# A change to a kernel

A Trainium2 kernel in Tile for eight cores. Each change is traced through the code before it is run; then its result is given, and at the end why.

## The inputs

From the reference program:

~~~python
kernel_name = 'mk_adj_resnorm_d1_adj_r2_c05e53'
_drawn_inputs = setup_float32
def setup_float32(seed: int=0):
    np.random.seed(seed)
    _w = jnp.asarray
    def _rec_inputs():
        import jax
        import jax.numpy as jnp
        _gk = jax.random.key(0)
        x = -0.0004039 + 1 * jax.random.normal(jax.random.fold_in(_gk, 1), (32, 256, 384), jnp.float32)
        _a = jax.random.bernoulli(jax.random.fold_in(_gk, 2), 0.03125, (32, 256, 256))
        _af = _a.astype(jnp.float32)
        adj = _af
        return (x, adj)
    x, adj = _rec_inputs()
    def _L0_gnn_setup():
        import jax, jax.numpy as jnp
        import numpy as np
        B, L, H = (8, 1024, 384)
        LN_EPS = 1e-12
        key = jax.random.key(0)
        ks = jax.random.split(key, 10)
        hidden_state = jax.random.normal(ks[0], (B, L, H), dtype=jnp.float32)
        adjacency = jax.random.randint(ks[1], (B, L, L), 0, 2).astype(jnp.float32)
        bound = 1.0 / np.sqrt(H)
        W_left = jax.random.normal(ks[2], (H, H), dtype=jnp.float32) * np.sqrt(2.0 / (H + H))
        b_left = jax.random.uniform(ks[3], (H,), minval=-bound, maxval=bound, dtype=jnp.float32)
        W_self = jax.random.normal(ks[4], (H, H), dtype=jnp.float32) * np.sqrt(2.0 / (H + H))
        b_self = jax.random.uniform(ks[5], (H,), minval=-bound, maxval=bound, dtype=jnp.float32)
        W_right = jax.random.normal(ks[6], (H, H), dtype=jnp.float32) * np.sqrt(2.0 / (H + H))
        b_right = jax.random.uniform(ks[7], (H,), minval=-bound, maxval=bound, dtype=jnp.float32)
        gamma = jnp.ones((H,), dtype=jnp.float32)
        beta = jnp.zeros((H,), dtype=jnp.float32)
        return {'hidden_state': hidden_state, 'adjacency': adjacency, 'W_left': W_left, 'b_left': b_left, 'W_self': W_self, 'b_self': b_self, 'W_right': W_right, 'b_right': b_right, 'gamma': gamma, 'beta': beta}
    _L0_gnn_all = _L0_gnn_setup()
    _L0_gnn_in = {k: v for k, v in _L0_gnn_all.items() if k in ('W_left', 'b_left', 'W_self', 'b_self', 'W_right', 'b_right', 'gamma', 'beta')}
    del _L0_gnn_all
    return {'x': x, 'adj': adj, 'L0_gnn_W_left': _L0_gnn_in['W_left'], 'L0_gnn_b_left': _L0_gnn_in['b_left'], 'L0_gnn_W_self': _L0_gnn_in['W_self'], 'L0_gnn_b_self': _L0_gnn_in['b_self'], 'L0_gnn_W_right': _L0_gnn_in['W_right'], 'L0_gnn_b_right': _L0_gnn_in['b_right'], 'L0_gnn_gamma': _L0_gnn_in['gamma'], 'L0_gnn_beta': _L0_gnn_in['beta']}
def setup_float32(seed=0):
    import zlib
    import numpy as np
    out = dict(_drawn_inputs(seed))
    spreads = {'L0_gnn_gamma': (1.0, 0.2), 'L0_gnn_beta': (0.0, 0.1)}
    factors = {'L0_gnn_b_self': 8.0}
    for name, (base, spread) in spreads.items():
        noise = np.random.default_rng([zlib.crc32(name.encode()), seed]).standard_normal(out[name].shape)
        drawn = base * np.exp(spread * noise) if base else spread * noise
        out[name] = jnp.asarray(drawn.astype(out[name].dtype))
    for name, factor in factors.items():
        out[name] = (out[name] * factor).astype(out[name].dtype)
    return out
def setup_inputs():
    return {k: jnp.asarray(v).astype(jnp.bfloat16) for k, v in setup_float32(0).items()}
~~~

## The kernel

This version passes the check below.

~~~python
import numpy as np
from concourse import bass, mybir
from concourse.libnrt import PhysicalAddress, get_dma_mask_from_physical, logical_to_physical_core_id
from concourse.masks import make_identity
ACT = mybir.ActivationFunctionType
ALU = mybir.AluOpType
AX = mybir.AxisListType
BF = mybir.dt.bfloat16
F32 = mybir.dt.float32
NAMES = ("left", "self", "right")
G, L, H, KT = 4, 256, 384, 3
def input_shard_spec():
    cores = ("core_a", "core_b", "hbm")
    return {"x": (cores, None, None), "adj": (cores, None, None)}
def kernel(tc, ins, outs):
    nc = tc.nc
    x, adj, out = ins["x"], ins["adj"], outs[0]
    W = [ins["L0_gnn_W_" + n] for n in NAMES]
    b = [ins["L0_gnn_b_" + n] for n in NAMES]
    scale = float(1.0 / np.sqrt(np.float32(H)))
    with (
        tc.tile_pool(name="sb", bufs=1) as sb,
        tc.tile_pool(name="tp", bufs=2, space=bass.MemoryType.PSUM) as tpp,
        tc.tile_pool(name="up", bufs=1, space=bass.MemoryType.PSUM) as upp,
        tc.tile_pool(name="pj", bufs=3, space=bass.MemoryType.PSUM) as pjp,
        tc.tile_pool(name="cx", bufs=1, space=bass.MemoryType.PSUM) as cxp,
    ):
        T = lambda shape, dt, name: sb.tile(shape, dt, name=name)
        xs = [T([128, 2, H], BF, f"x{g}") for g in range(G)]
        ads = [T([128, 2, L], BF, f"a{g}") for g in range(G)]
        ws = [T([128, KT, H], BF, f"w{j}") for j in range(3)]
        braw = T([128, 3, H], BF, "braw")
        bb = T([128, 3, H], BF, "bb")
        gam = T([128, H], BF, "gam")
        bet = T([128, H], BF, "bet")
        def load_x(g):
            nc.sync.dma_start(out=xs[g][:], in_=x[g].rearrange("(t p) d -> p t d", p=128))
        def load_a(g):
            nc.sync.dma_start(out=ads[g][:], in_=adj[g].rearrange("(t p) d -> p t d", p=128))
        nc.scalar.preload_act_table_set("natural_log_exp_and_others")
        ones = T([128, 128], BF, "ones")
        nc.vector.memset(ones[:], 1.0 / 128.0)
        ctr = T([128, 1], BF, "ctr")
        nc.vector.memset(ctr[:], -1.0 / H)
        c = [cxp.tile([128, 512], F32, name=f"c{lt}") for lt in range(2)]
        def load_w(j):
            nc.sync.dma_start(out=ws[j][:], in_=W[j].rearrange("(t p) d -> p t d", p=128))
        load_x(0)
        load_w(0)
        for j in range(3):
            nc.sync.dma_start(out=braw[:, j, :], in_=b[j][:].unsqueeze(0).broadcast_to([128, H]))
        load_w(1)
        load_w(2)
        load_a(0)
        load_x(1)
        nc.sync.dma_start(out=gam[:], in_=ins["L0_gnn_gamma"][:].unsqueeze(0).broadcast_to([128, H]))
        load_a(1)
        nc.sync.dma_start(out=bet[:], in_=ins["L0_gnn_beta"][:].unsqueeze(0).broadcast_to([128, H]))
        for g in range(2, G):
            load_x(g)
            load_a(g)
        def warm(n):
            for _ in range(n):
                nc.tensor.matmul(c[0][:, 0:128], lhsT=ones[:], rhs=ones[:], start=True, stop=True)
        ident = T([128, 128], BF, "ident")
        make_identity(nc, ident[:])
        msk = T([128, 3, 128], BF, "msk")
        nc.gpsimd.memset(msk[:], 1.0)
        nc.gpsimd.affine_select(out=msk[:, 0, :], in_=msk[:, 0, :], compare_op=ALU.is_gt, fill=0.0,
                                base=0, pattern=[[-1, 128]], channel_multiplier=1)
        nc.gpsimd.tensor_copy(msk[:, 1, :], ident[:])
        nc.gpsimd.affine_select(out=msk[:, 2, :], in_=msk[:, 2, :], compare_op=ALU.is_gt, fill=0.0,
                                base=0, pattern=[[1, 128]], channel_multiplier=-1)
        eps5 = T([128, 1], F32, "eps5")
        nc.gpsimd.memset(eps5[:], 1e-5)
        V = [T([128, 2, 3, 386], BF, f"v{g}") for g in range(G)]
        for g in range(G):
            nc.gpsimd.memset(V[g][:, :, :, 384:386], 1.0)
        bx = [T([128, 2, H], BF, f"bx{g}") for g in range(G)]
        def beta_x(g):
            nc.gpsimd.tensor_tensor(out=bx[g][:], in0=xs[g][:], in1=bet[:].unsqueeze(1).broadcast_to([128, 2, H]), op=ALU.add)
        wT = [T([128, KT, H], BF, f"wt{j}") for j in range(3)]
        junk = T([128, 2, H], BF, "junk")
        bsum = T([128, 3], F32, "bsum")
        wmean = T([128, 9], F32, "wmean")
        def biases():
            for j in range(3):
                nc.scalar.activation(junk[:, j % 2, :], braw[:, j, :], ACT.Identity, accum_out=bsum[:, j:j + 1])
        def biases_apply():
            nc.gpsimd.tensor_scalar(out=bsum[:], in0=bsum[:], scalar1=-1.0 / H, scalar2=None, op0=ALU.mult)
            for j in range(3):
                nc.gpsimd.tensor_scalar(out=bb[:, j, :], in0=braw[:, j, :], scalar1=bsum[:, j:j + 1], scalar2=None, op0=ALU.add)
        def weight_means(j):
            ps = tpp.tile([128, KT], F32, name="psm", tag="tp")
            for dt in range(KT):
                for et in range(KT):
                    nc.tensor.matmul(ps[:, dt:dt + 1], lhsT=ws[j][:, et, dt * 128:(dt + 1) * 128], rhs=ctr[:],
                                     start=dt == 0 and et == 0, stop=et == KT - 1, skip_group_check=True)
            nc.vector.tensor_copy(wmean[:, j * KT:(j + 1) * KT], ps[:])
        cb = [ci[:].bitcast(BF) for ci in c]
        def weights(j, act):
            for dt in range(KT):
                if j == 0:
                    ps = pjp.tile([128, H], BF, name="ps", tag="pj")[:]
                elif dt < 2:
                    ps = cb[dt][:, 0:H]
                else:
                    ps = tpp.tile([128, H], BF, name="ps", tag="tp")[:]
                k = j * KT + dt
                for et in range(KT):
                    nc.tensor.transpose(ps[:, et * 128:(et + 1) * 128], ws[j][:, et, dt * 128:(dt + 1) * 128], ident[:])
                if dt in act:
                    nc.scalar.activation(wT[j][:, dt, :], ps, ACT.Identity, bias=wmean[:, k:k + 1])
                else:
                    nc.vector.tensor_scalar(out=wT[j][:, dt, :], in0=ps, scalar1=wmean[:, k:k + 1], scalar2=None, op0=ALU.add)
        res = [T([128, 2, H], BF, f"res{g}") for g in range(G)]
        recv = T([128, G, 8, 2, H], BF, "recv")
        xT = [T([128, KT, L], BF, f"xT{g}") for g in range(G)]
        dl = [T([128, 2, L], BF, f"dl{g}") for g in range(G)]
        Z = [T([128, 2], F32, f"z{g}") for g in range(G)]
        def transpose_x(g):
            ps = tpp.tile([128, KT, L], BF, name="psx", tag="tp")
            for dt in range(KT):
                for t in range(2):
                    nc.tensor.transpose(ps[:, dt, t * 128:(t + 1) * 128], xs[g][:, t, dt * 128:(dt + 1) * 128], ident[:])
            if g == 0:
                nc.scalar.copy(xT[g][:, 0], ps[:, 0])
                nc.vector.tensor_copy(xT[g][:, 1:3], ps[:, 1:3])
            else:
                nc.scalar.copy(xT[g][:], ps[:])
        def scores(g):
            u = upp.tile([128, 2, L], F32, name="u")
            for lt in range(2):
                for dt in range(KT):
                    nc.tensor.matmul(u[:, lt, :], lhsT=xT[g][:, dt, lt * 128:(lt + 1) * 128], rhs=xT[g][:, dt, :],
                                     start=dt == 0 and lt == 0, stop=dt == KT - 1, skip_group_check=True)
            return u
        nmx = [T([128, 2], F32, f"nmx{g}") for g in range(G)]
        nms = [T([128, 2], F32, f"nms{g}") for g in range(G)]
        p = [T([128, 2, L], BF, f"p{g}") for g in range(G)]
        def row_max(g, u):
            nc.vector.tensor_reduce(out=nmx[g][:], in_=u[:], axis=AX.X, op=ALU.max, negate=True)
        def scale_max(g):
            nc.vector.tensor_scalar(out=nms[g][:], in0=nmx[g][:], scalar1=scale, scalar2=None, op0=ALU.mult)
        def exps(g, u):
            for lt in range(2):
                nc.scalar.activation(p[g][:, lt, :], u[:, lt, :], ACT.Exp, scale=scale, bias=nms[g][:, lt:lt + 1], accum_out=Z[g][:, lt:lt + 1])
        def delta(g):
            eng = nc.vector if g == 0 else nc.gpsimd
            eng.tensor_tensor(out=dl[g][:], in0=p[g][:], in1=ads[g][:], op=ALU.mult)
        def project(g, t, j, dve):
            pj = pjp.tile([128, H], F32, name="pj", tag="pj")
            for dt in range(KT):
                nc.tensor.matmul(pj[:], lhsT=xT[g][:, dt, t * 128:(t + 1) * 128], rhs=wT[j][:, dt, :],
                                 start=dt == 0, stop=dve and dt == KT - 1)
            if dve:
                nc.vector.tensor_tensor(out=V[g][:, t, j, 0:H], in0=pj[:], in1=bb[:, j, :], op=ALU.add)
            else:
                nc.tensor.matmul(pj[:], lhsT=ones[:], rhs=bb[:, j, :], start=False, stop=True)
                nc.scalar.copy(V[g][:, t, j, 0:H], pj[:])
        dd = [T([128, 2, 3, 128], BF, f"dd{g}") for g in range(G)]
        do = [T([128, 2, 128], BF, f"do{g}") for g in range(G)]
        def transpose_delta(g):
            ps = tpp.tile([128, 2, 2, 128], BF, name="psd", tag="tp")
            for mt in range(2):
                for lt in range(2):
                    nc.tensor.transpose(ps[:, mt, lt, :], dl[g][:, lt, mt * 128:(mt + 1) * 128], ident[:])
            flat = ps[:].rearrange("p a b c -> p (a b) c")
            nc.vector.tensor_tensor(out=dd[g][:], in0=flat[:, 0:4:3, :].unsqueeze(2).broadcast_to([128, 2, 3, 128]),
                                    in1=msk[:].unsqueeze(1).broadcast_to([128, 2, 3, 128]), op=ALU.mult)
            nc.scalar.copy(do[g][:], flat[:, 1:3, :])
        def aggregate(g, lt):
            terms = [(dd[g][:, lt, j, :], lt, j) for j in range(3)]
            terms.append((do[g][:, 1, :], 1, 0) if lt == 0 else (do[g][:, 0, :], 0, 2))
            for i, (lhsT, mt, j) in enumerate(terms):
                nc.tensor.matmul(c[lt][:, 0:385], lhsT=lhsT, rhs=V[g][:, mt, j, 0:385], start=i == 0, stop=i == 3)
        S2 = lambda name: [T([128, 2], F32, f"{name}{g}") for g in range(G)]
        ssq, sp, sq, v, lv, a, l2, r2, nb = (S2(k) for k in ("ssq", "sp", "sq", "vr", "lv", "a", "l2", "r2", "nb"))
        mw = [T([128, 2, 2], F32, f"mw{g}") for g in range(G)]
        tt = [T([128, 2, H], BF, f"tt{g}") for g in range(G)]
        y = [T([128, 2, H], BF, f"y{g}") for g in range(G)]
        def squares(g, lt, dve=False):
            if dve:
                nc.vector.scalar_tensor_tensor(out=junk[:, lt, :], in0=c[lt][:, 0:H], scalar=1.0, in1=c[lt][:, 0:H],
                                               op0=ALU.mult, op1=ALU.mult, accum_out=ssq[g][:, lt:lt + 1])
                return
            nc.scalar.activation(junk[:, lt, :], c[lt][:, 0:H], ACT.Square, accum_out=ssq[g][:, lt:lt + 1])
        def row_sum(g, lt):
            nc.vector.tensor_scalar(out=sp[g][:, lt:lt + 1], in0=Z[g][:, lt:lt + 1], scalar1=1e-10, scalar2=c[lt][:, 384:385], op0=ALU.mult, op1=ALU.add)
        def norm_var(g, s):
            nc.vector.scalar_tensor_tensor(out=sq[g][:, s], in0=sp[g][:, s], scalar=1e-12, in1=sp[g][:, s], op0=ALU.mult, op1=ALU.mult)
            nc.vector.scalar_tensor_tensor(out=v[g][:, s], in0=ssq[g][:, s], scalar=1.0 / H, in1=sq[g][:, s], op0=ALU.mult, op1=ALU.add)
        def norm_scale(g, s):
            nc.scalar.activation(lv[g][:, s], v[g][:, s], ACT.Ln)
            nc.scalar.activation(a[g][:, s], lv[g][:, s], ACT.Exp, scale=-0.5)
        def norm_apply(g, lt):
            nc.vector.scalar_tensor_tensor(out=tt[g][:, lt, :], in0=c[lt][:, 0:H], scalar=a[g][:, lt:lt + 1], in1=gam[:], op0=ALU.mult, op1=ALU.mult)
        def add_x(g, s):
            eng = nc.gpsimd if g + 1 < G and s.start == 1 else nc.vector
            eng.tensor_tensor(out=tt[g][:, s], in0=tt[g][:, s], in1=bx[g][:, s], op=ALU.add)
        def relu_x(g, s):
            nc.vector.tensor_tensor(out=y[g][:, s], in0=tt[g][:, s], in1=xs[g][:, s], op=ALU.max)
        st = [T([128, 2, 6], F32, f"st{g}") for g in range(G)]
        def stats(g, lt):
            nc.vector.bn_stats(st[g][:, lt, :], y[g][:, lt, :])
        def aggr(g, lt):
            nc.vector.bn_aggr(mw[g][:, lt, :], st[g][:, lt, :])
        def out_scale(g, s):
            nc.scalar.activation(l2[g][:, s], mw[g][:, s, 1], ACT.Ln, bias=eps5[:])
            nc.scalar.activation(r2[g][:, s], l2[g][:, s], ACT.Exp, scale=-0.5)
        def out_apply(g, lt):
            nc.vector.tensor_scalar(out=res[g][:, lt, :], in0=y[g][:, lt, :], scalar1=mw[g][:, lt, 0:1], scalar2=r2[g][:, lt:lt + 1],
                                    op0=ALU.subtract, op1=ALU.mult)
        pieces = [(g, lt, 0, 128) for g in range(G) for lt in range(2)]
        pieces[-1:] = [(G - 1, 1, 0, 64), (G - 1, 1, 64, 128)]
        ov = out.rearrange("(r g) (t p) d -> g p r t d", g=G, t=2)
        def gather(*which):
            for arm in tc.SwitchCoreId([mybir.EngineType.Pool, mybir.EngineType.SP]):
                r = arm.logical % 8
                base = (arm.logical - r) % 128
                phys = lambda k: logical_to_physical_core_id(base + k, arm.node_id_4 & 1, trn_type="TRN2")
                dst = phys(0)
                free = [get_dma_mask_from_physical(phys(k), dst) for k in range(8)]
                if r == 0:
                    if which[0] == 0:
                        cc.wait_entry_barrier(synchronizes=[recv[:]])
                    g, lo = pieces[which[0]][:2]
                    hi = pieces[which[-1]][1] + 1
                    nc.sync.dma_start(out=ov[g][:, 0, lo:hi], in_=res[g][:, lo:hi])
                else:
                    assert phys(r) == arm.pa.phys % 128
                    pa = PhysicalAddress.from_phys(dst)
                for i in which:
                    g, lt, p0, p1 = pieces[i]
                    if r == 0:
                        cc.wait_inc(cc.sems[i], sum(bin(free[k]).count("1") for k in range(1, 8)), acquire=[recv[p0:p1, g, 1:8, lt]])
                        nc.sync.dma_start(out=ov[g][p0:p1, 1:8, lt], in_=recv[p0:p1, g, 1:8, lt])
                    else:
                        cc.remote_dma(recv[p0:p1, g, r, lt], res[g][p0:p1, lt],
                                      remote_sem=cc.sems[i], pid=pa.pnc, routing_id=pa.rid, dma_engine_mask=free[r])
        s01, e0, e1 = slice(0, 2), slice(0, 1), slice(1, 2)
        with (tc.collective(replica_groups=[list(range(8))], shared_outs=[recv[:]], sems=len(pieces)) as cc,
              tc.manual_schedule(engines={mybir.EngineType.PE, mybir.EngineType.Activation, mybir.EngineType.DVE, mybir.EngineType.Pool})):
            warm(22)
            transpose_x(0)
            weight_means(0)
            weights(0, ())
            u = scores(0)
            biases()
            biases_apply()
            weight_means(1)
            weights(1, (0, 1))
            weight_means(2)
            project(0, 0, 0, True)
            row_max(0, u)
            weights(2, (0, 1))
            project(0, 1, 0, True)
            scale_max(0)
            exps(0, u)
            beta_x(0)
            project(0, 0, 1, True)
            project(0, 1, 1, True)
            transpose_x(1)
            delta(0)
            project(0, 0, 2, True)
            project(0, 1, 2, True)
            transpose_delta(0)
            u = scores(1)
            transpose_x(2)
            row_max(1, u)
            scale_max(1)
            exps(1, u)
            aggregate(0, 0)
            row_sum(0, 0)
            squares(0, 0)
            aggregate(0, 1)
            delta(1)
            beta_x(1)
            for g in range(1, G):
                h, more = g - 1, g + 1 < G
                row_sum(h, 1)
                squares(h, 1)
                if more:
                    u = scores(g + 1)
                else:
                    transpose_delta(g)
                norm_var(h, s01)
                norm_scale(h, s01)
                if more:
                    row_max(g + 1, u)
                norm_apply(h, 1)
                if more:
                    scale_max(g + 1)
                norm_apply(h, 0)
                add_x(h, e1)
                project(g, 0, 0, False)
                if more:
                    exps(g + 1, u)
                    beta_x(g + 1)
                project(g, 0, 1, True)
                add_x(h, e0)
                project(g, 0, 2, False)
                if more:
                    transpose_delta(g)
                if g + 2 < G:
                    transpose_x(g + 2)
                relu_x(h, e0)
                relu_x(h, e1)
                project(g, 1, 0, False)
                if more:
                    stats(h, 0)
                    stats(h, 1)
                    aggr(h, 0)
                    aggr(h, 1)
                    project(g, 1, 1, True)
                    project(g, 1, 2, False)
                    delta(g + 1)
                    out_scale(h, s01)
                    aggregate(g, 0)
                    row_sum(g, 0)
                    squares(g, 0)
                    out_apply(h, 0)
                    out_apply(h, 1)
                    gather(2 * h, 2 * h + 1)
                    aggregate(g, 1)
            h, g = G - 2, G - 1
            aggregate(g, 0)
            row_sum(g, 0)
            squares(g, 0)
            stats(h, 0)
            norm_var(g, e0)
            stats(h, 1)
            project(g, 1, 1, False)
            aggr(h, 0)
            aggr(h, 1)
            norm_scale(g, e0)
            out_scale(h, s01)
            norm_apply(g, 0)
            project(g, 1, 2, False)
            out_apply(h, 0)
            out_apply(h, 1)
            gather(2 * h, 2 * h + 1)
            aggregate(g, 1)
            add_x(g, e0)
            relu_x(g, e0)
            row_sum(g, 1)
            squares(g, 1)
            stats(g, 0)
            norm_var(g, e1)
            aggr(g, 0)
            norm_scale(g, e1)
            out_scale(g, e0)
            norm_apply(g, 1)
            out_apply(g, 0)
            gather(2 * g)
            add_x(g, e1)
            relu_x(g, e1)
            stats(g, 1)
            aggr(g, 1)
            out_scale(g, e1)
            out_apply(g, 1)
            gather(2 * g + 1, 2 * g + 2)
~~~

## The check

Each version is built for the chip and then run in the instruction-level simulator with its race detector on. The run must end, and the outputs must be finite and agree with the reference within bounds. A version can fail by a data race, a semaphore race, a deadlock, NaN or inf, wrong values, a read of memory that it has not written, or a refusal by the build. The simulator fills memory that was never written with NaN and refuses most reads of bytes that still belong to an earlier tile. Tile gives a tile its slot at its first write; tiles of one tag take their slots in the order in which the code first writes them, while other ready work may be reordered; a deadlock over slots is found when the kernel is built. The race detector takes semaphore waits and drains, with what follows from them, as order. Queue order serves between TensorE's matmuls and transposes, except in the row-tile case below; on another engine it does not order a compute instruction's write after an earlier compute instruction's read, whatever the distance. It also counts as data races, when nothing orders them, two engines on one PSUM bank and 32-partition quadrant, reads included; two matmuls from different row tiles of one tiling mode into one bank and quadrant; and two Pool instructions in which different Q7 cores both read or both write the same 16 partitions, the cores being counted from each operand's start partition. A wait on an engine's compute instruction covers its earlier compute instructions. Most reads of SBUF or PSUM bytes last written under another tensor's name are refused, padding included.

## Change 1, to the kernel above

~~~diff
--- before.py
+++ after.py
@@ -71,6 +71,8 @@
         nc.gpsimd.tensor_copy(msk[:, 1, :], ident[:])
         nc.gpsimd.affine_select(out=msk[:, 2, :], in_=msk[:, 2, :], compare_op=ALU.is_gt, fill=0.0,
                                 base=0, pattern=[[1, 128]], channel_multiplier=-1)
+        mhalf = T([128, 2], F32, "mhalf")
+        nc.gpsimd.memset(mhalf[:], -0.5)
         eps5 = T([128, 1], F32, "eps5")
         nc.gpsimd.memset(eps5[:], 1e-5)
         V = [T([128, 2, 3, 386], BF, f"v{g}") for g in range(G)]
@@ -171,11 +173,11 @@
             nc.scalar.copy(do[g][:], flat[:, 1:3, :])
         def aggregate(g, lt):
             terms = [(dd[g][:, lt, j, :], lt, j) for j in range(3)]
-            terms.append((do[g][:, 1, :], 1, 0) if lt == 0 else (do[g][:, 0, :], 0, 2))
+            terms.insert(2, (do[g][:, 1, :], 1, 0) if lt == 0 else (do[g][:, 0, :], 0, 2))
             for i, (lhsT, mt, j) in enumerate(terms):
                 nc.tensor.matmul(c[lt][:, 0:385], lhsT=lhsT, rhs=V[g][:, mt, j, 0:385], start=i == 0, stop=i == 3)
         S2 = lambda name: [T([128, 2], F32, f"{name}{g}") for g in range(G)]
-        ssq, sp, sq, v, lv, a, l2, r2, nb = (S2(k) for k in ("ssq", "sp", "sq", "vr", "lv", "a", "l2", "r2", "nb"))
+        ssq, sp, sq, vr, lv, a, l2, r2, nb = (S2(k) for k in ("ssq", "sp", "sq", "vr", "lv", "a", "l2", "r2", "nb"))
         mw = [T([128, 2, 2], F32, f"mw{g}") for g in range(G)]
         tt = [T([128, 2, H], BF, f"tt{g}") for g in range(G)]
         y = [T([128, 2, H], BF, f"y{g}") for g in range(G)]
@@ -187,12 +189,26 @@
             nc.scalar.activation(junk[:, lt, :], c[lt][:, 0:H], ACT.Square, accum_out=ssq[g][:, lt:lt + 1])
         def row_sum(g, lt):
             nc.vector.tensor_scalar(out=sp[g][:, lt:lt + 1], in0=Z[g][:, lt:lt + 1], scalar1=1e-10, scalar2=c[lt][:, 384:385], op0=ALU.mult, op1=ALU.add)
+        def eps_var(g, s):
+            nc.vector.scalar_tensor_tensor(out=sq[g][:, s], in0=sp[g][:, s], scalar=1e-12, in1=sp[g][:, s], op0=ALU.mult, op1=ALU.mult)
         def norm_var(g, s):
-            nc.vector.scalar_tensor_tensor(out=sq[g][:, s], in0=sp[g][:, s], scalar=1e-12, in1=sp[g][:, s], op0=ALU.mult, op1=ALU.mult)
-            nc.vector.scalar_tensor_tensor(out=v[g][:, s], in0=ssq[g][:, s], scalar=1.0 / H, in1=sq[g][:, s], op0=ALU.mult, op1=ALU.add)
+            eps_var(g, s)
+            nc.vector.scalar_tensor_tensor(out=vr[g][:, s], in0=ssq[g][:, s], scalar=1.0 / H, in1=sq[g][:, s], op0=ALU.mult, op1=ALU.add)
         def norm_scale(g, s):
-            nc.scalar.activation(lv[g][:, s], v[g][:, s], ACT.Ln)
+            nc.scalar.activation(lv[g][:, s], vr[g][:, s], ACT.Ln)
             nc.scalar.activation(a[g][:, s], lv[g][:, s], ACT.Exp, scale=-0.5)
+        def norm_scale_pool(g, s):
+            nc.gpsimd.tensor_tensor(out=a[g][:, s], in0=vr[g][:, s], in1=mhalf[:, s], op=ALU.pow)
+        def out_scale_pool(g, s):
+            nc.gpsimd.tensor_scalar(out=l2[g][:, s], in0=mw[g][:, s, 1], scalar1=1e-5, scalar2=None, op0=ALU.add)
+            nc.gpsimd.tensor_tensor(out=r2[g][:, s], in0=l2[g][:, s], in1=mhalf[:, s], op=ALU.pow)
+        def norm_var_pool(g, lt):
+            k = slice(lt, lt + 1)
+            nc.gpsimd.tensor_scalar(out=vr[g][:, k], in0=ssq[g][:, k], scalar1=1.0 / H, scalar2=sq[g][:, k], op0=ALU.mult, op1=ALU.add)
+        def scale_gamma(g, lt):
+            nc.vector.tensor_tensor(out=tt[g][:, lt, :], in0=c[lt][:, 0:H], in1=gam[:], op=ALU.mult)
+        def norm_add_x(g, lt):
+            nc.vector.scalar_tensor_tensor(out=tt[g][:, lt, :], in0=tt[g][:, lt, :], scalar=a[g][:, lt:lt + 1], in1=bx[g][:, lt, :], op0=ALU.mult, op1=ALU.add)
         def norm_apply(g, lt):
             nc.vector.scalar_tensor_tensor(out=tt[g][:, lt, :], in0=c[lt][:, 0:H], scalar=a[g][:, lt:lt + 1], in1=gam[:], op0=ALU.mult, op1=ALU.mult)
         def add_x(g, s):
@@ -208,6 +224,10 @@
         def out_scale(g, s):
             nc.scalar.activation(l2[g][:, s], mw[g][:, s, 1], ACT.Ln, bias=eps5[:])
             nc.scalar.activation(r2[g][:, s], l2[g][:, s], ACT.Exp, scale=-0.5)
+        def out_apply_act(g, lt):
+            k = slice(lt, lt + 1)
+            nc.gpsimd.tensor_scalar(out=nb[g][:, k], in0=mw[g][:, lt, 0:1], scalar1=r2[g][:, k], scalar2=-1.0, op0=ALU.mult, op1=ALU.mult)
+            nc.scalar.activation(res[g][:, lt, :], y[g][:, lt, :], ACT.Identity, scale=r2[g][:, k], bias=nb[g][:, k])
         def out_apply(g, lt):
             nc.vector.tensor_scalar(out=res[g][:, lt, :], in0=y[g][:, lt, :], scalar1=mw[g][:, lt, 0:1], scalar2=r2[g][:, lt:lt + 1],
                                     op0=ALU.subtract, op1=ALU.mult)
@@ -276,87 +296,96 @@
             aggregate(0, 1)
             delta(1)
             beta_x(1)
-            for g in range(1, G):
-                h, more = g - 1, g + 1 < G
+            for g in range(1, G - 1):
+                h = g - 1
                 row_sum(h, 1)
                 squares(h, 1)
-                if more:
-                    u = scores(g + 1)
-                else:
-                    transpose_delta(g)
+                u = scores(g + 1)
                 norm_var(h, s01)
                 norm_scale(h, s01)
-                if more:
-                    row_max(g + 1, u)
+                row_max(g + 1, u)
                 norm_apply(h, 1)
-                if more:
-                    scale_max(g + 1)
+                scale_max(g + 1)
                 norm_apply(h, 0)
                 add_x(h, e1)
                 project(g, 0, 0, False)
-                if more:
-                    exps(g + 1, u)
-                    beta_x(g + 1)
+                exps(g + 1, u)
+                beta_x(g + 1)
                 project(g, 0, 1, True)
                 add_x(h, e0)
                 project(g, 0, 2, False)
-                if more:
-                    transpose_delta(g)
+                transpose_delta(g)
                 if g + 2 < G:
                     transpose_x(g + 2)
                 relu_x(h, e0)
                 relu_x(h, e1)
                 project(g, 1, 0, False)
-                if more:
-                    stats(h, 0)
-                    stats(h, 1)
-                    aggr(h, 0)
-                    aggr(h, 1)
-                    project(g, 1, 1, True)
-                    project(g, 1, 2, False)
-                    delta(g + 1)
-                    out_scale(h, s01)
-                    aggregate(g, 0)
-                    row_sum(g, 0)
-                    squares(g, 0)
-                    out_apply(h, 0)
-                    out_apply(h, 1)
-                    gather(2 * h, 2 * h + 1)
-                    aggregate(g, 1)
+                stats(h, 0)
+                stats(h, 1)
+                aggr(h, 0)
+                aggr(h, 1)
+                project(g, 1, 1, True)
+                project(g, 1, 2, False)
+                delta(g + 1)
+                out_scale(h, s01)
+                aggregate(g, 0)
+                row_sum(g, 0)
+                squares(g, 0)
+                out_apply(h, 0)
+                out_apply(h, 1)
+                gather(2 * h, 2 * h + 1)
+                aggregate(g, 1)
             h, g = G - 2, G - 1
+            row_sum(h, 1)
+            squares(h, 1)
+            transpose_delta(g)
+            norm_var(h, s01)
+            norm_scale_pool(h, s01)
+            project(g, 0, 0, False)
+            norm_apply(h, 1)
+            norm_apply(h, 0)
+            add_x(h, e1)
+            project(g, 1, 0, False)
+            add_x(h, e0)
+            project(g, 0, 1, False)
+            relu_x(h, e0)
+            relu_x(h, e1)
+            project(g, 0, 2, False)
+            stats(h, 0)
+            stats(h, 1)
             aggregate(g, 0)
             row_sum(g, 0)
-            squares(g, 0)
-            stats(h, 0)
-            norm_var(g, e0)
-            stats(h, 1)
-            project(g, 1, 1, False)
             aggr(h, 0)
             aggr(h, 1)
-            norm_scale(g, e0)
-            out_scale(h, s01)
-            norm_apply(g, 0)
+            squares(g, 0)
+            eps_var(g, e0)
+            out_scale_pool(h, s01)
+            project(g, 1, 1, False)
+            out_apply(h, 0)
+            out_apply_act(h, 1)
+            norm_var_pool(g, 0)
+            norm_scale_pool(g, e0)
+            gather(2 * h, 2 * h + 1)
             project(g, 1, 2, False)
-            out_apply(h, 0)
-            out_apply(h, 1)
-            gather(2 * h, 2 * h + 1)
+            scale_gamma(g, 0)
             aggregate(g, 1)
-            add_x(g, e0)
+            norm_add_x(g, 0)
             relu_x(g, e0)
             row_sum(g, 1)
+            stats(g, 0)
             squares(g, 1)
-            stats(g, 0)
-            norm_var(g, e1)
+            eps_var(g, e1)
+            norm_var_pool(g, 1)
+            norm_scale_pool(g, e1)
             aggr(g, 0)
-            norm_scale(g, e1)
-            out_scale(g, e0)
-            norm_apply(g, 1)
+            out_scale_pool(g, e0)
+            scale_gamma(g, 1)
             out_apply(g, 0)
             gather(2 * g)
-            add_x(g, e1)
+            norm_add_x(g, 1)
             relu_x(g, e1)
             stats(g, 1)
             aggr(g, 1)
-            out_scale(g, e1)
+            out_scale_pool(g, e1)
             out_apply(g, 1)
             gather(2 * g + 1, 2 * g + 2)
~~~

### Trace

1. The diff, hunk by hunk.
 - New SBUF tile `mhalf` [128,2] F32, set to -0.5 by Pool.
 - `aggregate`: the off-diagonal term moves from index 3 to index 2; it touches banks `c[0]`, `c[1]`, tiles `dd`, `do`, `V`.
 - `v` is renamed `vr`, and `norm_var` splits out `eps_var` (tiles `sq`, `vr`).
 - New Pool helpers: `norm_scale_pool`, `out_scale_pool`, `norm_var_pool`. New DVE helpers: `scale_gamma`, `norm_add_x`.
 - New `out_apply_act`: Pool writes `nb`, ScalarE writes `res`.
 - The loop now runs g = 1, 2. The old g = 3 trip joins a rewritten tail, with gathers of pieces 4..8.

2. Names. Is any use of `v` left? `v[g]` stood only in `norm_var` and `norm_scale`, and both now say `vr[g]`. `nb` was already in the S2 list. `mhalf` adds 8 bytes before padding. PSUM pools are unchanged: tp 2 + up 1 + pj 3 + cx 2 = 8 banks. Closed.

3. `aggregate` order. For lt=0 the terms are (dd j0, V[:,0,0]), (dd j1, V[:,0,1]), (do[1], V[:,1,0]), (dd j2, V[:,0,2]). For lt=1 they are V[:,1,0], V[:,1,1], (do[0], V[:,0,2]), V[:,1,2]. There are four terms, so `start=i == 0` and `stop=i == 3` still frame the group. The sum is the same set of products, and the start matmul clears the bits of its own bank, which no other group has open. Closed by the term count.

4. Who writes V[3] before the two reads? The tail issues `project(g, 0, 0)`, `project(g, 1, 0)`, `project(g, 0, 1)`, `project(g, 0, 2)`, then `aggregate(g, 0)`, which needs exactly those four. Next come `project(g, 1, 1)` and `project(g, 1, 2)`, before `aggregate(g, 1)`. Column 384 comes from the early Pool memset of `V[g][:, :, :, 384:386]`. Every writer precedes its reader.

5. Loop trips. g=1: h=0, `scores(2)`, `exps(2)`, `beta_x(2)`, `transpose_delta(1)`, `transpose_x(3)`, `delta(2)`, gather(0,1). g=2: h=1, `scores(3)`, `exps(3)`, `beta_x(3)`, `transpose_delta(2)`, no `transpose_x(4)` because `g + 2 < G` is 4 < 4, `delta(3)`, gather(2,3), `aggregate(2, 1)`. The last trip ends with c[0] holding (2,0) and c[1] holding (2,1). The tail thus finds xT[3], dl[3], Z[3] and bx[3] written. Nothing from the old third trip is lost: `row_sum(h, 1)`, `squares(h, 1)`, `transpose_delta(g)`, `norm_var(h, s01)`, the scale, both applies, adds and relus are in the tail.

6. Could `aggregate(3, 0)` overwrite c[0] before group 2 is done with it? `norm_apply(h, 0)` reads c[0] and precedes it in the text; `norm_apply(h, 1)` reads c[1] and precedes `aggregate(g, 1)`. Tile records each write after a read and places the wait. For group 3, `row_sum`, `squares` and `scale_gamma` on c[0] are a DVE, a ScalarE and a DVE access to one bank. The Trainium skill on PSUM counts reads against reads as collisions when engines overlap; Tile serializes such same-bank pairs of engines. `aggregate(g, 1)` next to `scale_gamma(g, 0)` is bank c[1] against c[0]. No fault.

7. Pool operands. Is any in PSUM? `norm_var_pool` reads `ssq` and `sq`; `norm_scale_pool` reads `vr` and `mhalf`; `out_scale_pool` reads `mw`, `l2` and `mhalf`; `out_apply_act` reads `mw` and `r2`. All are `sb` tiles. This matters because the Trainium skill forbids GpSimd any PSUM access, and the c reads stay on DVE: `row_sum`, `scale_gamma`.

8. Shapes. `mw[g][:, s, 1]` with s01 is [128,2] with step 2, into `l2` [128,2]; with e0 it is [128,1]. `mhalf[:, s]` matches in both cases. `nb[g][:, k]` and `mw[g][:, lt, 0:1]` are [128,1]. A pointer scalar on a Pool `tensor_scalar` already occurs in `biases_apply`; here both scalar slots are filled, one an immediate. `op=ALU.pow` in a Pool `tensor_tensor` is new. The Trainium skill does not say whether that op is accepted there, so a small build risk remains open; nothing printed shows a refusal.

9. Values of pow. `vr` = ssq/384 + 1e-12·sp², a sum of non-negative terms with the softmax spread making it positive; to the power -0.5 this equals the former exp(-0.5·ln). `l2` = var + 1e-5 > 0, and again to -0.5. No NaN arises from a negative base.

10. Algebra. Was `a` dropped? `scale_gamma`: tt = c·gam. `norm_add_x`: tt·a + bx, equal to the former c·a·gam + bx with one more bf16 rounding position of the same relative size. `out_apply_act`: nb = mean·r2·(-1), then Identity(y·r2 + nb) = (y - mean)·r2. The result matches `out_apply`. `relu_x` is unchanged.

11. First reads of the small tiles. `eps_var(g, e0)` follows `row_sum(g, 0)`; `norm_var_pool(g, 0)` follows `squares(g, 0)` and `eps_var(g, e0)`; `norm_scale_pool(g, e0)` follows that; `norm_add_x(g, 0)` follows it and `scale_gamma(g, 0)`. For lt=1: `row_sum`, `squares`, `eps_var`, `norm_var_pool`, `norm_scale_pool`, `scale_gamma`, `norm_add_x(g, 1)`. `out_scale_pool(g, e0)` follows `aggr(g, 0)`, and the e1 form follows `aggr(g, 1)`. `mhalf` is written in the prologue under its own name. Each is in place.

12. Pool neighbours. Consecutive Pool steps such as `l2` then pow read what the previous one wrote. The Trainium skill on GPSIMD warns only where a different core wrote the partitions; here every operand starts at partition 0 with 128 rows, so each core reads its own sixteen, and Tile adds the dependency besides. The two-core clause of the detector does not apply either.

13. Deadlock with `gather`. PE, Activation, DVE and Pool keep code order. gather(4,5) needs res[2] from DVE (`out_apply(h, 0)`) and from ScalarE (`out_apply_act(h, 1)`); the latter needs Pool's `nb`, issued before the gather. Pool work after it waits only on text written earlier. On core 0 a `wait_inc` may hold Pool, but cores 1..7 only send, waiting on nothing that core 0 does after the entry barrier. Does the barrier move? `which[0] == 0` is still the loop's first gather. No cycle.

14. Semaphores and pieces. Gathers are (0,1), (2,3), (4,5), (6), (7,8): nine pieces, each once, as `sems=len(pieces)` asks; increments and `wait_inc` counts are untouched. res[2][:,1] now has a ScalarE writer, and the core-0 `dma_start` and `remote_dma` read it as a tracked tile.

15. Slots. `transpose_delta(3)` takes a tp slot after `transpose_delta(2)`, whose readers come earlier; six tail `project` calls cycle three pj slots, each freed by the ScalarE copy in the same call. No slot waits on later text.

16. Weighing. The only open point is Pool's pow, not shown refused. The riskiest new access is ScalarE's write of `res[g][:, lt, :]` read by the gather, closed by `out_apply_act(h, 1)` preceding `gather(2 * h, 2 * h + 1)` with `nb` earlier on Pool. A pass is to be expected.

Verdict before the run: it passes the check (chance of passing: 84 in 100).

### Result

The version passed the check.

## Why change 1 passed

A near version was refused by the build:

~~~text
AssertionError: tensor_scalar on nc.gpsimd: op0=pow and op1=bypass must each be one of bypass, add, subtract, mult, max, min, is_equal, is_gt, is_ge, is_le, is_lt, the Pool engine's TENSOR_SCALAR op set (neuron-cc: NCC_IXCG966 "Instruction engine check failed (Pool)"; a bit-vector op pair is a Vector-engine-only form there, NCC_IBIR766). not_equal and the bit-vector ops run on nc.vector.tensor_scalar; divide, pow, mod and abs_max on neither engine's tensor_scalar
~~~

From that version to this one:

~~~diff
--- before.py
+++ after.py
@@ -72,4 +72,6 @@
         nc.gpsimd.affine_select(out=msk[:, 2, :], in_=msk[:, 2, :], compare_op=ALU.is_gt, fill=0.0,
                                 base=0, pattern=[[1, 128]], channel_multiplier=-1)
+        mhalf = T([128, 2], F32, "mhalf")
+        nc.gpsimd.memset(mhalf[:], -0.5)
         eps5 = T([128, 1], F32, "eps5")
         nc.gpsimd.memset(eps5[:], 1e-5)
@@ -197,7 +199,8 @@
             nc.scalar.activation(a[g][:, s], lv[g][:, s], ACT.Exp, scale=-0.5)
         def norm_scale_pool(g, s):
-            nc.gpsimd.tensor_scalar(out=a[g][:, s], in0=vr[g][:, s], scalar1=-0.5, scalar2=None, op0=ALU.pow)
+            nc.gpsimd.tensor_tensor(out=a[g][:, s], in0=vr[g][:, s], in1=mhalf[:, s], op=ALU.pow)
         def out_scale_pool(g, s):
-            nc.gpsimd.tensor_scalar(out=r2[g][:, s], in0=mw[g][:, s, 1], scalar1=1e-5, scalar2=-0.5, op0=ALU.add, op1=ALU.pow)
+            nc.gpsimd.tensor_scalar(out=l2[g][:, s], in0=mw[g][:, s, 1], scalar1=1e-5, scalar2=None, op0=ALU.add)
+            nc.gpsimd.tensor_tensor(out=r2[g][:, s], in0=l2[g][:, s], in1=mhalf[:, s], op=ALU.pow)
         def norm_var_pool(g, lt):
             k = slice(lt, lt + 1)
~~~

The easiest place to break was the power of -0.5 on Pool, which replaces the Ln and Exp pair of ScalarE.

The near version wrote it as `nc.gpsimd.tensor_scalar(..., scalar1=-0.5, scalar2=None, op0=ALU.pow)`. The build's message names exactly `op0=pow and op1=bypass`, which is that line in `norm_scale_pool`. Its `out_scale_pool`, with `op1=ALU.pow`, breaks the same rule, though the message does not name it. The rule comes from the message: Pool's `tensor_scalar` takes only bypass, add, subtract, mult, max, min and five comparisons, and pow runs on neither engine's `tensor_scalar`.

The passing version writes `nc.gpsimd.tensor_tensor(..., in1=mhalf[:, s], op=ALU.pow)`. The exponent is a tensor set by `nc.gpsimd.memset(mhalf[:], -0.5)`, and the added 1e-5 stands alone in a `tensor_scalar` with `op0=ALU.add`, which is in the set. The pass shows that the build and simulator take pow in Pool's `tensor_tensor`; a run on a chip is not run.

The other new Pool `tensor_scalar` lines use mult and add only, and read SBUF tiles. `aggregate(g, 0)` reads four `V` blocks, each projected earlier in the tail.

The trace in hindsight. The forecast was right. Step 8 reached the deciding operand but left pow in Pool's `tensor_tensor` as an open risk, a guess; the pass settles it for the build. Step 16 kept pow as the only open point, though it called the `res` write the riskiest new access.

Step 7, "the c reads stay on DVE": `squares` reads `c` on ScalarE. What the step needs still holds, since no Pool line reads `c`.

Step 9, "the softmax spread making it positive": a row without edges gives ssq = 0. What keeps `vr` positive is `Z` times 1e-10 in `row_sum`: Z is about 1 or more, so sq is about 1e-32 or more.

Step 10, "one more bf16 rounding position": `tt` is rounded twice before (`norm_apply`, `add_x`) and twice after (`scale_gamma`, `norm_add_x`).

Step 13, "a `wait_inc` may hold Pool": by default it executes nothing and holds no engine; later accesses to the acquired `recv` pieces wait.

To carry over. When arithmetic moves to Pool, check each ALU op against the set of the exact instruction form: pow was refused in `tensor_scalar` but passed in `tensor_tensor` with the exponent held in a tile.
